# A change to a kernel

A Trainium2 kernel in raw Bass. Each change is traced through the code before it is run; then its result is given, and at the end why.

## The inputs

The reference program's inputs, by name, type and shape:

~~~text
L0_attn_x: float32 [2, 1024, 256]
L0_attn_Wq: float32 [256, 256]
L0_attn_bq: float32 [256]
L0_attn_Wk: float32 [256, 64]
L0_attn_bk: float32 [64]
L0_attn_Wv: float32 [256, 64]
L0_attn_bv: float32 [64]
L0_attn_Wo: float32 [256, 256]
L0_attn_bo: float32 [256]
L0_ffn_w_gate: int8 [256, 1024]
L0_ffn_w_up: int8 [256, 1024]
L0_ffn_w_down: int8 [1024, 256]
L0_ffn_s_gate: float32 [1024]
L0_ffn_s_up: float32 [1024]
L0_ffn_s_down: float32 [256]
L1_attn_Wq: float32 [256, 2048]
L1_attn_Wk: float32 [256, 2048]
L1_attn_Wv: float32 [256, 2048]
L1_attn_Wa: float32 [256, 16]
L1_attn_ba: float32 [16]
L1_attn_Wb: float32 [256, 16]
L1_attn_bb: float32 [16]
L1_attn_Wg: float32 [256, 2048]
L1_attn_Wo: float32 [2048, 256]
L1_attn_conv_q_w: float32 [2048, 1, 4]
L1_attn_conv_q_b: float32 [2048]
L1_attn_conv_k_w: float32 [2048, 1, 4]
L1_attn_conv_k_b: float32 [2048]
L1_attn_conv_v_w: float32 [2048, 1, 4]
L1_attn_conv_v_b: float32 [2048]
L1_attn_ln_w: float32 [128]
L1_attn_ln_b: float32 [128]
L1_ffn_up_weight: float32 [1024, 256]
L1_ffn_down_weight: float32 [256, 1024]
L1_ffn_up_scale: float32 [1024]
L1_ffn_down_scale: float32 [256]
L1_ffn_output_scale: float32 [1]
~~~

## The kernel

This version passes the check below. Parts that the changes do not touch are left out, as marked.

~~~python
from contextlib import ExitStack, contextmanager
import numpy as np
import concourse.bass as bass
from concourse import mybir
F32 = mybir.dt.float32
BF16 = mybir.dt.bfloat16
ALU = mybir.AluOpType
ACT = mybir.ActivationFunctionType
AX = mybir.AxisListType
B, T, E = 2, 1024, 256
P = 128
NT = B * T // P
TB = T // P
KE = E // P
TOK = B * T
HQ, HKV, D = 32, 8, 8
G = HQ // HKV
BIG = -1.0e30
HALF = 512
EPS = 1e-5
@contextmanager
def phase(nc):
    before = nc.snapshot_sems()
# ... lines 24 to 27 left out
class Loop:
    def __init__(self):
        self.i = 0
    def at(self, n, per):
        return n + self.i * per
def load_and_project(nc, ps, x_tok, cst, dram, w, later):
    with phase(nc) as ctx:
        sb = lambda n, s, d=F32: ctx.enter_context(nc.sbuf_tensor(n, s, d))
        sem = lambda n: nc.alloc_semaphore(n)
        xT = sb("p_xT", [P, KE, TOK])
# ... lines 38 to 51 left out
        ident, v_aug = cst["ident"], cst["v_aug"]
        x_in, w_in = sem("p_x_in"), sem("p_w_in")
# ... lines 54 to 58 left out
        low, stored = sem("p_low"), [sem("p_stored0"), sem("p_stored1")]
# ... lines 60 to 203 left out
def attention(nc, ps, y_tok, cst, dram):
    with phase(nc) as ctx:
        sb = lambda n, s, d=F32: ctx.enter_context(nc.sbuf_tensor(n, s, d))
        sem = lambda n: nc.alloc_semaphore(n)
        ident, identb, neg_qk, neg_kq, v_aug = (cst[n] for n in ("ident", "identb", "neg_qk", "neg_kq", "v_aug"))
# ... lines 209 to 226 left out
        high, rest, mid, rest2, low = (sem(f"a_{n}") for n in ("high", "rest", "mid", "rest2", "low"))
# ... lines 228 to 289 left out
        def _(sp):
            lp = Loop()
            def load(dst_q, dst_k, u, arrived):
                b, kv = u // HKV, u % HKV
                for j in range(len(Q_PARTS)):
                    sp.dma_start(dst_q[j * D:(j + 1) * D, :, :],
                                 dram["q"][Q_PARTS[j], bass.ds(kv * (G * D), G * D), bass.ds(b * T, T)]
                                 .rearrange("(g d) t -> d g t", d=D)).then_inc(arrived, 16)
                    sp.dma_start(dst_k[j * D:(j + 1) * D, :],
                                 dram["k"][K_PARTS[j], bass.ds(kv * D, D), bass.ds(b * T, T)]).then_inc(arrived, 16)
# ... lines 300 to 358 left out
        def _(pe):
            lp = Loop()
            n_item, n_step, n_pv, n_out = [0], [0], [0], [0]
            def item(it):
                kind, u, g, x = it
                p, bank = u % 2, S1 + n_item[0] % 2
# ... lines 365 to 379 left out
            def scores(u, s):
                j, g = s // G, s % G
                p, bank = u % 2, ST + 2 * (s % 2)
# ... lines 383 to 398 left out
            def products(u, j, half):
                p = u % 2
                first = half == 0 or j * P >= HALF
# ... lines 402 to 437 left out
        def _(act):
# ... lines 439 to 441 left out
            def exponentials(u, s):
# ... lines 443 to 447 left out
                bank = ST + 2 * (s % 2)
# ... lines 449 to 464 left out
        def _(dve):
# ... lines 466 to 469 left out
            def item(it):
                kind, u, g, x = it
                p, bank = u % 2, S1 + n_item[0] % 2
# ... lines 473 to 509 left out
class Norm:
    def __init__(self, nc, ctx, name, x_tok, cst):
        sb = lambda n, s, d=F32: ctx.enter_context(nc.sbuf_tensor(f"{name}_{n}", s, d))
        sem = lambda n: nc.alloc_semaphore(f"{name}_{n}")
        self.nc, self.x, self.pow_half = nc, x_tok, cst["pow_half"]
        self.tmp, self.st = sb("tmp", [P, BT, E]), sb("st", [P, BT, 6])
        self.mv, self.rs = sb("mv", [P, 2, BT, 2]), sb("rs", [P, 2, 2, BT])
        self.chain, self.links = sem("chain"), 0
        self.stats, self.eps_in, self.rstd, self.done = sem("stats"), sem("eps_in"), sem("rstd"), sem("normed")
    def link(self, dve, ins):
        self.links += 1
        ins.then_inc(self.chain, 1)
        dve.wait_ge(self.chain, self.links)
    def residual(self, dve, n, acc, scale, freed):
        nc, xs = self.nc, self.x[:, n * BT:(n + 1) * BT, :]
        if scale is None:
            ins = nc.vector.tensor_tensor(xs, acc, xs, ALU.add)
        else:
            self.link(dve, nc.vector.tensor_tensor(self.tmp[:], acc, scale.unsqueeze(1).to_broadcast([P, BT, E]), ALU.mult))
            ins = nc.vector.tensor_tensor(xs, self.tmp[:], xs, ALU.add)
# ... lines 530 to 559 left out
def output_projection(nc, ps, x_tok, y_tok, cst, w):
    with phase(nc) as ctx:
        sb = lambda n, s, d=F32: ctx.enter_context(nc.sbuf_tensor(n, s, d))
        sem = lambda n: nc.alloc_semaphore(n)
        yT = sb("o_yT", [P, 2, KE, HALF])
        wo, bo = sb("o_wo", [P, KE, E]), sb("o_bo", [P, E])
        w_in, biased = sem("o_w_in"), sem("o_biased")
        turned, evacuated, projected, freed = sem("o_turned"), sem("o_evacuated"), sem("o_projected"), sem("o_freed")
        norm = Norm(nc, ctx, "o", x_tok, cst)
        ident = cst["ident"]
# ... lines 570 to 625 left out
class Weights:
    def __init__(self, nc, ctx, t, w):
        sb = lambda n, s, d=F32: ctx.enter_context(nc.sbuf_tensor(f"{t}_{n}", s, d))
        self.t, self.w, self.n_up = t, w, w["up"].shape[0]
        self.arrived, self.count = ctx.enter_context(nc.semaphore(f"{t}_w_in")), 0
# ... lines 631 to 642 left out
        for dst, src in loads:
            sp.dma_start(dst, src).then_inc(self.arrived, 16)
        self.count = 16 * len(loads)
def feed_forward(nc, ps, x_tok, cst, w, gated, out=None):
    t, NU = w.t, w.n_up
    with phase(nc) as ctx:
        sb = lambda n, s, d=F32: ctx.enter_context(nc.sbuf_tensor(f"{t}_{n}", s, d))
        sem = lambda n: nc.alloc_semaphore(f"{t}_{n}")
        xT, x_rest = sb("xT", [P, KE, HALF]), sb("x_rest", [P, KE, HALF])
# ... lines 652 to 662 left out
        ident = cst["ident"]
# ... lines 664 to 716 left out
        def _(act):
# ... lines 718 to 721 left out
            def high_x(n):
# ... lines 723 to 727 left out
                for k in range(KE):
# ... lines 729 to 731 left out
                    nc.scalar.activation(xp[:, n % 2, 0, k, :], xT[:, k, :], ACT.Copy).then_inc(x_high, 1)
# ... lines 733 to 749 left out
            for n in range(BLK):
                for c in range(NC):
# ... lines 752 to 757 left out
                    if gated:
                        nc.scalar.activation(h1[:, m % 2], ps[:, UP + 2 * (m % 2), :], ACT.Silu, scale=w.up_scale[:, 0, c:c + 1]).then_inc(act_done, 1)
                    else:
                        nc.scalar.activation(h[:, m % DEEP], ps[:, UP + 2 * (m % 2), :], ACT.Relu, scale=w.up_scale[:, 0, c:c + 1]).then_inc(h_ready, 1)
# ... lines 762 to 777 left out
        def _(dve):
            dve.wait_ge(w.arrived, w.count)
            if not gated:
                nc.vector.tensor_scalar(wu[:, 0], w.up[:, 0], 0.0, None, ALU.is_lt).then_inc(neg, 1)
                nc.vector.tensor_scalar(wd[:], w.down, 0.0, None, ALU.is_lt).then_inc(neg, 1)
                nc.vector.tensor_scalar(w.down_scale[:], w.down_scale[:], w.out_scale[:, 0:1], None, ALU.mult).then_inc(folded, 1)
# ... lines 784 to 786 left out
            def rest_x(n):
                for k in range(KE):
# ... lines 789 to 791 left out
                    nc.vector.tensor_tensor(x_rest[:, k, :], xT[:, k, :], xp[:, n % 2, 0, k, :], ALU.subtract).then_inc(x_left, 1)
# ... lines 793 to 805 left out
            def low(m):
# ... lines 807 to 815 left out
            for n in range(BLK):
                for c in range(NC):
                    m = n * NC + c
                    if gated:
# ... lines 820 to 822 left out
                        nc.vector.scalar_tensor_tensor(h[:, m % DEEP], ps[:, UP + 2 * (m % 2) + 1, :], w.up_scale[:, 1, c:c + 1],
                                                       h1[:, m % 2], ALU.mult, ALU.mult).then_inc(h_ready, 1)
# ... lines 825 to 846 left out
            close(BLK - 1)
            norm.statistics(dve, BLK - 1, freed)
            norm.normalise(dve, BLK - 1)
H, DK = 16, 128
# ... lines 851 to 858 stand in the diff
    bias = np.stack([g[f"L1_attn_conv_{n}_b"].reshape(H, DK) for n in "kqv"])
    par = np.concatenate([conv.transpose(1, 2, 0, 3).reshape(H, DK, 12), bias.transpose(1, 2, 0),
                          np.zeros((H, DK, 1), np.float32)], 2)
    rows, cols = np.arange(P)[:, None], np.arange(P)[None, :]
# ... lines 863 to 887 stand in the diff
        logits, zs, mags, exps, lns, las, chain = (sem(n) for n in ("logits", "zs", "mags", "exps", "lns", "las", "chain"))
        sums, decays, ones_made = sem("sums"), sem("decays"), sem("ones_made")
        ident, upto, above, below = cst["ident"], cst["upto"], cst["above"], cst["below"]
        NG = NT // 4 * KE
        block = ctx.enter_context(nc.Block())
        by_unit = lambda t: t.rearrange("p (b c) h -> p b h c", b=B)
        @block.sync
# ... lines 895 to 900 stand in the diff
        @block.tensor
        def _(pe):
            for g in range(NG):
# ... lines 904 to 911 left out
            pe.wait_ge(w_in, 32)
            for n in range(NT):
                for k in range(KE):
# ... lines 915 to 920 stand in the diff
            for n, m in enumerate((above, upto, below, ones)):
                nc.tensor.matmul(ps[:, 4 + n, 0:HUNITS * TB], m[:], flat, start=True, stop=True).then_inc(sums, 1)
        @block.scalar
        def _(act):
            for g in range(0, NG, 2):
                act.wait_ge(turned, g + 1)
# ... lines 927 to 933 stand in the diff
            for n in range(4):
                nc.scalar.activation(gl[:, n, :], ps[:, 4 + n, 0:HUNITS * TB], ACT.Exp).then_inc(decays, 1)
        @block.vector
        def _(dve):
            n = [0]
            def link(ins):
                n[0] += 1
                ins.then_inc(chain, 1)
                dve.wait_ge(chain, n[0])
            for g in range(1, NG, 2):
                dve.wait_ge(turned, g + 1)
                nc.vector.tensor_copy(xT[:, g % KE, g // KE * HALF:(g // KE + 1) * HALF], ps[:, g % 2, :]).then_inc(out_d, 1)
            dve.wait_ge(w_in, 32)
            dve.wait_ge(logits, 1)
            nc.vector.tensor_tensor(z[:], ps[:, 2, :].rearrange("p (n h) -> p n h", h=2 * H),
                                    bab[:].unsqueeze(1).to_broadcast([P, NT, 2 * H]), ALU.add).then_inc(zs, 1)
            dve.wait_ge(zs, 1)
            nc.vector.scalar_tensor_tensor(mag[:], z[:, :, 0:H], -1.0, z[:, :, 0:H], ALU.mult, ALU.max).then_inc(mags, 1)
            dve.wait_ge(exps, 2)
# ... lines 953 to 998 stand in the diff
        tn = sb("tn", [64, TB, 64])
        y2 = sb("y2", [P, TB, 64])
        tt = two("tt", [P, TB, P])
# ... lines 1002 to 1004 left out
        o_g = two("o_g", [P, T])
        st6, mv, ve, rs = sb("st6", [P, 2, TB, 6]), sb("mv", [P, TB, 2]), sb("ve", [P, TB]), sb("rs", [P, TB])
        c_in, c_made = nc.alloc_semaphore("d_c_in"), nc.alloc_semaphore("d_c_made")
# ... lines 1008 to 1024 stand in the diff
        PROJ, RING, INV, KS, QS = 0, 2, 4, 6, 7
        LV = 2 * len(LEVELS)
        LOOPED = (HUNITS - 4) // 2
# ... lines 1028 to 1046 stand in the diff
        late += [(PLACES["turn_v"], ("v_turn", 0)), (PLACES["turn_v"] + 0.01, ("v_turn", 1)), (PLACES["turn_k"], ("k_turn", 0)), (PLACES["turn_k"] + 0.001, ("k_turn", 1))]
        scan = spread([("scan", c, k) for c in range(TB) for k in range(3)], PLACES["scan"], PLACES["scan_end"])
        post = [(PLACES["stats"], ("stats",))] + spread([("norm", 0), ("norm", 1)], PLACES["norm"], PLACES["norm"] + 0.02)
        post += spread([("o_turn", 0), ("o_turn", 1)], PLACES["turn_o"], PLACES["turn_o"] + 0.03)
# ... lines 1051 to 1056 left out
        class Engine:
# ... lines 1058 to 1060 left out
            def wait(self, name, n, k):
                s, count, start = SEM[name]
                self.eng.wait_ge(s, self.lp.at(n * count + k + start, 2 * count))
            def passed(self):
                self.eng.sem_inc(past[self.eng], 1)
            def walk(self, do):
                def steps(lst, base):
                    for n, s in lst:
                        if s[0] in do:
                            do[s[0]](n, n + base, *s[1:])
                steps([(0, s) for _, s in sorted(early)], 0)
                steps(stage((0, late), (1, early)), 0)
                steps(stage((0, scan), (1, late), (2, early)), 0)
                with self.eng.Fori(0, LOOPED) as i:
                    self.lp.i = i
                    steps(stage((0, post), (1, scan), (2, late), (3, early)), i * 2)
                    steps(stage((1, post), (2, scan), (3, late), (4, early)), i * 2)
                self.lp.i = LOOPED - 1
                for parts in (((2, post), (3, scan), (4, late), (5, early)), ((3, post), (4, scan), (5, late)), ((4, post), (5, scan)), ((5, post),)):
                    steps(stage(*parts), 2 * (LOOPED - 1))
        inc = lambda ins, name: ins.then_inc(SEM[name][0], 1)
        @block.sync
        def _(sp):
# ... lines 1084 to 1090 stand in the diff
                             a["dw"][bass.ds(h, 1)].rearrange("o p k i d -> (o p) (k i d)")).then_inc(w_in[p], 16)
                sp.dma_start(par[p][:], a["dpar"][bass.ds(h, 1)].rearrange("o p n -> (o p) n")).then_inc(w_in[p], 16)
            def ahead(n, u):
                E_.wait("silu", n, 3)
                fetch(n % 2, u + 2)
            def fetch_gate(p, u):
                sp.dma_start(wg[p][:].rearrange("p k d -> p (k d)"),
                             a["dwg"][bass.ds(u % H, 1)].rearrange("o p k d -> (o p) (k d)")).then_inc(wg_in[p], 16)
            def ahead_gate(n, u):
                E_.wait("gproj", n, 2)
                fetch_gate(n % 2, u + 2)
            def fetch_wo(p, u):
                sp.dma_start(wo[p][:], a["wo1"].rearrange("(h p) n -> h p n", p=P)[bass.ds(u % H, 1)].rearrange("o p n -> (o p) n")).then_inc(wo_in[p], 16)
# ... lines 1104 to 1122 stand in the diff
            for n in range(2, 4):
                ahead_wo(n, HUNITS - 6 + n)
        @block.gpsimd
# ... lines 1126 to 1173 stand in the diff
            W = E_.wait
            pe.sem_inc(SEM["pw"][0], 2 * TB)
            pe.sem_inc(SEM["o_turned"][0], 4)
            pe.sem_inc(SEM["outp"][0], 8)
            def ring(reader):
                n = len(E_.ring)
                if n >= 2:
                    W(*E_.ring[n - 2])
                E_.ring.append(reader)
                return RING + n % 2
            def proj(n, u, i, h):
                p = n % 2
                if i == 0 and h == 0:
                    pe.wait_ge(w_in[p], E_.lp.at(32 * (n // 2 + 1), 32))
# ... lines 1188 to 1195 left out
            def gate_(n, u, h):
                bank = ring(("graw", n, h + 1))
                if h == 0:
                    pe.wait_ge(wg_in[n % 2], E_.lp.at(16 * (n // 2 + 1), 16))
                for k in range(KE):
# ... lines 1201 to 1215 stand in the diff
                    last = nc.tensor.transpose(ps[:, bank, c * P:(c + 1) * P], kq[n % 2][:, 4 * j + c, 0, :], ident[:])
                inc(last, "k_turned")
            def v_turn(n, u, j):
                bank = ring(("v_tok", n, j + 1))
# ... lines 1220 to 1223 left out
            def packed(h, lhs, rhs):
                for c in range(h * TB // 2, (h + 1) * TB // 2):
                    for q in range(NQ):
                        r = slice(q * QB, (q + 1) * QB)
                        last = nc.tensor.matmul(ps[r, INV + h, c * QB:(c + 1) * QB], lhs(c, r), rhs[r, c, :], start=True, stop=True)
# ... lines 1229 to 1235 stand in the diff
                E_.passed()
                inc(packed(h, lambda c, r: ap[n % 2][r, c, 0, r], tp), "y")
            def z(n, u, l, h):
                W("ym", n, 2 * l + h + 1)
# ... lines 1240 to 1249 left out
            def z64(n, u):
# ... lines 1251 to 1265 left out
            def z128(n, u):
# ... lines 1267 to 1297 left out
                    inc(nc.tensor.matmul(ps[:, QS, 0:P], ap[p][:, c, 1, :], w_sb[:], start=True, stop=True), "pw")
            def o_turn(n, u, j):
                bank = ring(("affine", n, j + 1))
# ... lines 1301 to 1304 left out
            def out(n, u, q):
                bank = ring(("added", n, q + 1))
                if q == 0:
                    pe.wait_ge(wo_in[n % 2], E_.lp.at(16 * (n // 2 + 1), 16))
                W("gated", n, q // 2 + 1)
                for t in range(2):
# ... lines 1311 to 1317 stand in the diff
        def _(act):
            E_ = Engine(act)
            W = E_.wait
            def raw_(n, u, i, h):
# ... lines 1322 to 1325 left out
                inc(nc.scalar.activation(raw[i][:, c], ps[:, PROJ + h, :], ACT.Copy), "raw")
            def gate_(n, u, h):
                bank = RING + len(E_.ring) % 2
                E_.ring.append(0)
# ... lines 1330 to 1343 stand in the diff
            def v_turn(n, u, j):
                bank = RING + len(E_.ring) % 2
                E_.ring.append(0)
                W("v_turned", n, j + 1)
                W("pw", n - 2, TB)
                inc(nc.scalar.activation(vtok[n % 2][:, 4 * j:4 * j + 4, :].rearrange("p c d -> p (c d)"), ps[:, bank, :], ACT.Copy), "v_tok")
            def diag(n, u):
# ... lines 1351 to 1360 left out
            def z64(n, u):
# ... lines 1362 to 1366 left out
            def z128(n, u):
# ... lines 1368 to 1376 left out
            def o_turn(n, u, j):
                bank = RING + len(E_.ring) % 2
                E_.ring.append(0)
                W("o_turned", n, j + 1)
                W("gated", n - 1, j + 1)
                inc(nc.scalar.activation(o_aff[:, j * HALF:(j + 1) * HALF], ps[:, bank, :], ACT.Identity, bias=ln2[:, 1:2],
# ... lines 1383 to 1390 stand in the diff
            E_ = Engine(dve)
            W = E_.wait
            dve.sem_inc(SEM["o"][0], 1)
            dve.sem_inc(SEM["gated"][0], 4)
            dve.sem_inc(SEM["added"][0], 4)
            nc.vector.memset(ps[:, INV, :], 0.0).then_inc(c_made, 1)
            def conv(n, u, i, m):
                d, j = m + 1, 2 - m
                if m == 0:
# ... lines 1400 to 1428 stand in the diff
                W("k_turned", n, j + 1)
                inc(nc.vector.tensor_tensor(ktok[n % 2][:, 4 * j:4 * j + 4, :], ps[:, bank, :].rearrange("p (c d) -> p c d", d=P),
                                            ss[n % 2][:, S_BGC, 4 * j:4 * j + 4].unsqueeze(2).to_broadcast([P, 4, P]), ALU.mult), "k_tok")
            def v_turn(n, u, j):
# ... lines 1433 to 1439 stand in the diff
                    r = slice(q * QB, (q + 1) * QB)
                    inc(nc.vector.tensor_tensor(ttp[r, cs], ap[n % 2][r, cs, 0, r], first[r].unsqueeze(1).to_broadcast([QB, TB // 2, QB]),
                                                ALU.mult), "first")
                W("first", n, (h + 1) * NQ)
                inc(nc.vector.tensor_tensor(ttp[:, cs], ttp[:, cs], eye[:].unsqueeze(1).to_broadcast([P, TB // 2, QB]), ALU.add), "ttp0")
            def first_(n, u):
# ... lines 1446 to 1452 left out
                inc(nc.vector.tensor_tensor(ym[:, cs], half_of(h), low[:, l].unsqueeze(1).to_broadcast([P, TB // 2, QB]), ALU.mult), "ym")
# ... lines 1454 to 1456 left out
                inc(nc.vector.tensor_tensor(tp[:, cs], tp[:, cs], half_of(h), ALU.subtract), "tp")
# ... lines 1458 to 1461 left out
                inc(nc.vector.tensor_copy(ym[:], v), "ym")
# ... lines 1463 to 1465 left out
            def scan_(n, u, c, part):
# ... lines 1467 to 1471 left out
                elif part == 2:
                    if c < TB - 1:
# ... lines 1474 to 1476 left out
                        else:
                            ins = nc.vector.scalar_tensor_tensor(state[:], state[:], ss[p][:, S_GC, c:c + 1], ps[:, KS, 0:P], ALU.mult, ALU.add)
# ... lines 1479 to 1483 left out
                    else:
                        W("qs_out", n, c)
                        ins = nc.vector.tensor_tensor(o_sb[p][:, c, :], ps[:, QS, 0:P], os_[c % 2][:], ALU.add)
# ... lines 1487 to 1489 left out
            def stats(n, u):
# ... lines 1491 to 1506 left out
            def out(n, u, q):
                bank = RING + len(E_.ring) % 2
                E_.ring.append(0)
                xs = x_tok[:, bass.ds((u // H) * TB + 2 * q, 2), :]
# ... lines 1511 to 1519 stand in the diff
        norm = Norm(nc, ctx, "w", x_tok, cst)
        block = ctx.enter_context(nc.Block())
        @block.sync
        def _(sp):
# ... lines 1524 to 1532 left out
                if n >= 1:
                    norm.normalise(dve, n - 1)
            norm.normalise(dve, BLK - 1)
def delta_layer(nc, ps, x_tok, cst, a):
# ... lines 1537 to 1544 stand in the diff
    freqs = (np.float32(10000.0) ** (-(np.float32(2.0) * np.arange(D // 2, dtype=np.float32)) / np.float32(D))).astype(np.float32)
    theta = (pos * freqs[np.arange(P) % (D // 2)][:, None]).astype(np.float32)
    sign = np.where(np.arange(P) % D < D // 2, -1.0, 1.0).astype(np.float32)[:, None]
    return {
# ... lines 1549 to 1554 left out
def build(nc, a, out):
    ctx = ExitStack()
    with ctx:
        sb = lambda n, s, d=F32: ctx.enter_context(nc.sbuf_tensor(n, s, d))
        ps = ctx.enter_context(nc.psum_tensor("ps", [P, 8, HALF], F32))
        x_tok = sb("x_tok", [P, NT, E])
        cst = {"ident": sb("ident", [P, P]), "identb": sb("identb", [P, P], BF16), "neg_qk": sb("neg_qk", [P, P], BF16),
               "neg_kq": sb("neg_kq", [P, P], BF16), "pow_half": sb("pow_half", [P, 8]), "above": sb("above", [P, P]),
               "upto": sb("upto", [P, P]), "below": sb("below", [P, P])}
        scratch = {"x": a["x"].rearrange("(n p) c -> n p c", p=P),
                   "q": nc.dram_tensor("scratch_q", [3, HQ * D, TOK], BF16).ap(),
                   "k": nc.dram_tensor("scratch_k", [3, HKV * D, TOK], BF16).ap()}
        o = out.rearrange("(n p) c -> n p c", p=P)
        cst["in"], cst["in_n"] = ctx.enter_context(nc.semaphore("c_in")), 64
        made = ctx.enter_context(nc.semaphore("c_made"))
        with nc.Block() as block:
# ... lines 1571 to 1578 left out
            def _(dve):
                dve.wait_ge(cst["in"], cst["in_n"])
                nc.vector.tensor_copy(cst["identb"][:], cst["ident"][:]).then_inc(made, 1)
                nc.vector.tensor_scalar(cst["neg_qk"][:], cst["above"][:], BIG, None, ALU.mult).then_inc(made, 1)
                nc.vector.tensor_scalar(cst["neg_kq"][:], cst["upto"][:], -BIG, BIG, ALU.mult, ALU.add).then_inc(made, 1)
        first_ffn = ExitStack()
        w0 = Weights(nc, first_ffn, "g", {"up": a["f0_up"], "down": a["f0_down"], "up_scale": a["f0_us"], "down_scale": a["f0_ds"]})
        with ExitStack() as layer:
            cst["v_aug"] = layer.enter_context(nc.sbuf_tensor("v_aug", [P, NT, HKV, VW], F32))
            for name, shape in (("q1", [P, G, T]), ("k1", [P, T]), ("q2", [P, G, T]), ("k2", [P, T])):
                cst[name] = [layer.enter_context(nc.sbuf_tensor(f"{name}_{p}", shape, BF16)) for p in range(2)]
# ... lines 1590 to 1601 left out
        feed_forward(nc, ps, x_tok, cst, w1, False, out=o)
# ... lines 1603 to 1629 left out
~~~

## The check

Each version is built for the chip and then run in the instruction-level simulator with its race detector on. The run must end, and the outputs must be finite and agree with the reference within bounds. A version can fail by a data race, a semaphore race, a deadlock, NaN or inf, wrong values, a read of memory that it has not written, or a refusal by the build. The simulator fills memory that was never written with NaN and refuses most reads of bytes that still belong to an earlier tile. The race detector takes semaphore waits and drains, with what follows from them, as order. Queue order serves between TensorE's matmuls and transposes, except in the row-tile case below; on another engine it does not order a compute instruction's write after an earlier compute instruction's read, whatever the distance. It also counts as data races, when nothing orders them, two engines on one PSUM bank and 32-partition quadrant, reads included; two matmuls from different row tiles of one tiling mode into one bank and quadrant; and two Pool instructions in which different Q7 cores both read or both write the same 16 partitions, the cores being counted from each operand's start partition. A wait on an engine's compute instruction covers its earlier compute instructions. Most reads of SBUF or PSUM bytes last written under another tensor's name are refused, padding included.

## Change 1, to the kernel above

~~~diff
--- before.py
+++ after.py
@@ -851,8 +851,10 @@
 HUNITS = B * H
 QB = 32
 LEVELS = (2, 4, 8, 16)
-S_LA, S_BETA, S_NGEX, S_G, S_BGC, S_GC = range(6)
-NS = 6
+S_BETA, S_NGEX, S_G, S_BGC, S_GC = range(5)
+NS = 5
+KK = 1.0 / DK
+W1 = P + 1
 def delta_inputs(g):
     w = np.stack([g["L1_attn_" + n].reshape(KE, P, H, DK) for n in ("Wk", "Wq", "Wv", "Wg")])
     conv = np.stack([g[f"L1_attn_conv_{n}_w"].reshape(H, DK, 4) for n in "kqv"])
@@ -863,25 +865,24 @@
     r, c = np.arange(P)[:, None] % QB, np.arange(QB)[None, :]
     low = [((r // n) % 2 == 1) & (c // n == r // n - 1) for n in LEVELS]
     first = (r % 2 == 0) & (c == r + 1)
-    half = 0.5 * np.ones((1, 16), np.float32)
-    half[0, 0:4] = half[0, 12] = 0.5 * DK ** -0.5
     return {
         "dw": w[:3].transpose(3, 2, 1, 0, 4), "dwg": w[3].transpose(2, 1, 0, 3), "dpar": par, "wab": np.concatenate([g["L1_attn_Wa"], g["L1_attn_Wb"]], 1),
         "bab": np.concatenate([g["L1_attn_ba"], g["L1_attn_bb"]]), "ln": np.stack([g["L1_attn_ln_w"], g["L1_attn_ln_b"]], 1),
         "wo1": g["L1_attn_Wo"],
-        "c_half": half.astype(np.float32),
         "c_below": (rows > cols).astype(np.float32),
         "c_low": np.stack(low, 1).astype(np.float32),
         "c_first": -first.astype(np.float32),
         "c_eye": (r == c).astype(np.float32),
     }
-def delta_scalars(nc, ps, x_tok, xT, sc, cst, a):
+def delta_scalars(nc, ps, x_tok, xT, sc, cst, a, alpha_rows):
     with phase(nc) as ctx:
         sb = lambda n, s, d=F32: ctx.enter_context(nc.sbuf_tensor(f"e_{n}", s, d))
         sem = lambda n: nc.alloc_semaphore(f"e_{n}")
         wab, bab, ones = sb("wab", [P, KE, 2 * H]), sb("bab", [P, 2 * H]), sb("ones", [P, P])
         z, mag, em, ln1 = sb("z", [P, NT, 2 * H]), sb("mag", [P, NT, H]), sb("em", [P, NT, H]), sb("ln1", [P, NT, H])
-        eb, eb1 = sb("eb", [P, NT, H]), sb("eb1", [P, NT, H])
+        eb, eb1 = sb("eb", [P, NT, 2 * H]), sb("eb1", [P, NT, 2 * H])
+        al, alT = sb("al", [P, HUNITS * TB]), sb("alT", [P, 2, P])
+        al_made, al_turned, al_out, al_stored = sem("al_made"), sem("al_turned"), sem("al_out"), sem("al_stored")
         gl = sb("gl", [P, 4, HUNITS * TB])
         la = sb("la", [P, HUNITS, TB])
         w_in, turned, out_a, out_d = sem("w_in"), sem("turned"), sem("out_a"), sem("out_d")
@@ -895,6 +896,9 @@
         def _(sp):
             sp.dma_start(wab[:], a["wab"].rearrange("(k p) n -> p k n", p=P)).then_inc(w_in, 16)
             sp.dma_start(bab[:], a["bab"].partition_broadcast(P)).then_inc(w_in, 16)
+            sp.wait_ge(al_out, 2)
+            sp.dma_start(alpha_rows.rearrange("(j p) t -> p j t", p=P), alT[:]).then_inc(al_stored, 16)
+            sp.wait_ge(al_stored, 16)
         @block.gpsimd
         def _(pool):
             nc.gpsimd.memset(ones[:], 1.0).then_inc(ones_made, 1)
@@ -915,6 +919,9 @@
                     last = nc.tensor.matmul(ps[:, 2, n * 2 * H:(n + 1) * 2 * H], xT[:, k, n * P:(n + 1) * P], wab[:, k, :],
                                             start=(k == 0), stop=(k == KE - 1))
             last.then_inc(logits, 1)
+            pe.wait_ge(al_made, B)
+            for j in range(2):
+                nc.tensor.transpose(ps[:, 3, j * P:(j + 1) * P], al[:, j * P:(j + 1) * P], ident[:]).then_inc(al_turned, 1)
             pe.wait_ge(las, B)
             pe.wait_ge(ones_made, 1)
             flat = la[:].rearrange("p u c -> p (u c)")
@@ -927,7 +934,7 @@
                 nc.scalar.activation(xT[:, g % KE, g // KE * HALF:(g // KE + 1) * HALF], ps[:, g % 2, :], ACT.Copy).then_inc(out_a, 1)
             act.wait_ge(mags, 1)
             nc.scalar.activation(em[:], mag[:], ACT.Exp, scale=-1.0).then_inc(exps, 1)
-            nc.scalar.activation(eb[:], z[:, :, H:2 * H], ACT.Exp, scale=-1.0).then_inc(exps, 1)
+            nc.scalar.activation(eb[:], z[:], ACT.Exp, scale=-1.0).then_inc(exps, 1)
             act.wait_ge(exps, 1)
             nc.scalar.activation(ln1[:], em[:], ACT.Ln, bias=1.0).then_inc(lns, 1)
             act.wait_ge(sums, 4)
@@ -953,46 +960,49 @@
             link(nc.vector.tensor_scalar(eb1[:], eb[:], 1.0, None, ALU.add))
             link(nc.vector.reciprocal(eb[:], eb1[:]))
             for b in range(B):
-                link(nc.vector.tensor_copy(sc[:, b * H:(b + 1) * H, S_BETA, :], by_unit(eb[:])[:, b]))
+                nc.vector.tensor_copy(al[:].rearrange("p (u c) -> p u c", c=TB)[:, b * H:(b + 1) * H, :], by_unit(eb[:, :, 0:H])[:, b]).then_inc(al_made, 1)
+            for b in range(B):
+                link(nc.vector.tensor_scalar(sc[:, b * H:(b + 1) * H, S_BETA, :], by_unit(eb[:, :, H:2 * H])[:, b], KK, None, ALU.mult))
             dve.wait_ge(lns, 1)
             for b in range(B):
                 nc.vector.scalar_tensor_tensor(la[:, b * H:(b + 1) * H, :], by_unit(z[:, :, 0:H])[:, b], 0.0, by_unit(ln1[:])[:, b],
                                                ALU.min, ALU.subtract).then_inc(las, 1)
             dve.wait_ge(las, B)
-            link(nc.vector.tensor_copy(sc[:, :, S_LA, :], la[:]))
+            for j in range(2):
+                dve.wait_ge(al_turned, j + 1)
+                nc.vector.tensor_copy(alT[:, j, :], ps[:, 3, j * P:(j + 1) * P]).then_inc(al_out, 1)
             dve.wait_ge(decays, 4)
             u = lambda t: t.rearrange("p (u c) -> p u c", c=TB)
-            link(nc.vector.tensor_scalar(sc[:, :, S_NGEX, :], u(gl[:, 0]), -1.0, None, ALU.mult))
-            link(nc.vector.tensor_copy(sc[:, :, S_G, :], u(gl[:, 1])))
-            link(nc.vector.tensor_tensor(sc[:, :, S_BGC, :], u(gl[:, 2]), sc[:, :, S_BETA, :], ALU.mult))
+            link(nc.vector.tensor_scalar(sc[:, :, S_NGEX, :], u(gl[:, 0]), -KK, None, ALU.mult))
+            link(nc.vector.tensor_scalar(sc[:, :, S_G, :], u(gl[:, 1]), KK, None, ALU.mult))
+            link(nc.vector.scalar_tensor_tensor(sc[:, :, S_BGC, :], u(gl[:, 2]), 1.0 / KK, sc[:, :, S_BETA, :], ALU.mult, ALU.mult))
             link(nc.vector.tensor_copy(sc[:, :, S_GC, :], u(gl[:, 3])))
 PLACES = {
-    "load": 0.0427, "first_proj": 0.04, "proj_step": 0.25, "second_half": 0.0727, "tap": 0.1516, "conv": 0.1646, "conv_step": 0.04, "tanh": 0.25,
+    "load": 0.0427, "first_proj": 0.04, "proj_step": 0.25, "second_half": 0.0727, "tap": 0.1516, "conv": 0.1646, "conv_step": 0.04,
     "silu_end": 0.0906, "pair_end": 0.2877, "mask_0": 0.26, "mask_1": 0.4215, "inverse": 0.44, "join": 0.75, "join_end": 0.9848,
     "gate": 0.5, "gate_end": 0.8, "turn_v": 0.7624, "turn_k": 0.99,
     "scan": 0.0, "scan_end": 0.988,
     "stats": 0.0013, "norm": 0.0973, "turn_o": 0.1226, "out": 0.2, "out_end": 0.3676,
 }
-def delta_heads(nc, ps, x_tok, xT, sc, cst, a):
+def delta_heads(nc, ps, x_tok, xT, sc, cst, a, alpha_rows):
     with phase(nc) as ctx:
         sb = lambda n, s, d=F32: ctx.enter_context(nc.sbuf_tensor(f"d_{n}", s, d))
         two = lambda n, s: [sb(f"{n}{p}", s) for p in range(2)]
         SEM = {}
         def sem(name, count, start=0):
             SEM[name] = (nc.alloc_semaphore("d_" + name), count, start)
-        ident, identb, neg_kq, upto, below = (cst[n] for n in ("ident", "identb", "neg_kq", "upto", "below"))
-        half, low, first, eye = sb("half", [P, 16]), sb("low", [P, len(LEVELS), QB]), sb("first", [P, QB]), sb("eye", [P, QB])
+        ident = cst["ident"]
+        low, first, eye = sb("low", [P, len(LEVELS), QB]), sb("first", [P, QB]), sb("eye", [P, QB])
         ln, ln2 = sb("ln", [P, 2]), sb("ln2", [P, 2])
         w, wg = two("w", [P, KE, 3, DK]), two("wg", [P, KE, DK])
         wo = two("wo", [P, E])
-        par, par2 = two("par", [P, 16]), two("par2_", [P, 16])
+        par = two("par", [P, 16])
         ss = two("ss", [P, NS, TB])
-        raw, acc, th = ([sb(f"{n}{i}", [P, T]) for i in range(3)] for n in ("raw", "acc", "th"))
+        raw, acc = ([sb(f"{n}{i}", [P, T]) for i in range(3)] for n in ("raw", "acc"))
         kq = two("kq", [P, TB, 2, P])
         vT = sb("vT", [P, T])
         gate = two("gate", [P, T])
-        seg = two("seg", [P, P])
-        dec = two("dec", [P, P + 1])
+        abc, eyeb, dec = two("abc", [P, TB, W1]), sb("eyeb", [P, TB, W1]), sb("dec", [P, TB, W1])
         ap = two("ap", [P, TB, 2, P])
         ktok, vtok = two("ktok", [P, TB, P]), two("vtok", [P, TB, P])
         tp, ttp, ym = (sb(n, [P, TB, QB]) for n in ("tp", "ttp", "ym"))
@@ -1008,17 +1018,18 @@
         w_in = [nc.alloc_semaphore(f"d_w_in{p}") for p in range(2)]
         wg_in = [nc.alloc_semaphore(f"d_wg_in{p}") for p in range(2)]
         wo_in = [nc.alloc_semaphore(f"d_wo_in{p}") for p in range(2)]
+        al_in = [nc.alloc_semaphore(f"d_al_in{p}") for p in range(2)]
         past = {eng: nc.alloc_semaphore(f"d_past{n}") for n, eng in enumerate((nc.tensor, nc.vector, nc.gpsimd))}
         for name, count, start in (
-                ("proj", 6, 0), ("gproj", 2, 0), ("pair", 8, 0), ("k_turned", 2, 0), ("v_turned", 2, 0), ("y", 9, 0), ("z", 9, 0), ("y2", 1, 0),
+                ("proj", 6, 0), ("gproj", 2, 0), ("pair", 4, 0), ("k_turned", 2, 0), ("v_turned", 2, 0), ("y", 9, 0), ("z", 9, 0), ("y2", 1, 0),
                 ("z2", 1, 0), ("ks", 7, 0), ("qs", 7, 0), ("w", 8, 0), ("pw", 8, 16), ("s", 7, 0),
                 ("o_turned", 2, 4), ("outp", 4, 8),
-                ("raw", 6, 0), ("graw", 2, 0), ("tanh", 3, 0), ("dec", 8, 0), ("v_tok", 2, 0), ("diag", 6, 0), ("off64", 3, 0), ("off128", 1, 0),
+                ("raw", 6, 0), ("graw", 2, 0), ("silu", 3, 0), ("v_tok", 2, 0), ("diag", 6, 0), ("off64", 3, 0), ("off128", 1, 0),
                 ("qs_out", 7, 0), ("w_out", 8, 0), ("affine", 2, 0),
-                ("conv", 9, 0), ("silu", 3, 0), ("ap", 8, 0), ("ap_a", 8, 0), ("k_tok", 2, 0), ("tp", 9, 0), ("ttp", 8, 0), ("ym", 9, 0),
+                ("conv", 9, 0), ("dec", 1, 0), ("ap", 4, 0), ("k_tok", 2, 0), ("tp", 9, 0), ("ttp", 8, 0), ("ym", 9, 0),
                 ("first", 8, 0), ("ttp0", 2, 0), ("y2_out", 1, 0), ("r", 7, 0), ("state", 7, 0), ("o", 8, 1), ("stats", 8, 0), ("mv", 1, 0), ("normed", 2, 0),
                 ("gated", 2, 4), ("added", 4, 4),
-                ("par", 1, 0), ("ss", 1, 0), ("tap", 3, 0), ("seg", 8, 0),
+                ("ss", 1, 0), ("eyeb", 1, 0), ("tap", 3, 0),
                 ("ve", 1, 0), ("rs", 1, 0)):
             sem(name, count, start)
         block = ctx.enter_context(nc.Block())
@@ -1028,19 +1039,18 @@
         NQ = P // QB
         def spread(steps, t0, t1):
             return [(t0 + (t1 - t0) * n / len(steps), s) for n, s in enumerate(steps)]
-        early = [(PLACES["load"], ("load",))]
+        early = []
         for i in range(3):
             t0 = PLACES["first_proj"] + PLACES["proj_step"] * i
             early += [(t0, ("proj", i, 0)), (t0 + 0.001, ("raw", i, 0)), (t0 + PLACES["second_half"], ("proj", i, 1)), (t0 + PLACES["second_half"] + 0.001, ("raw", i, 1)),
                       (t0 + PLACES["tap"], ("tap", i))]
             early += [(t0 + PLACES["conv"] + PLACES["conv_step"] * m, ("conv", i, m)) for m in range(3)]
-            early += [(t0 + PLACES["tanh"], ("tanh", i))]
         inverse = [("first",)]
         for l in range(len(LEVELS)):
             inverse += [("level", l)]
         joined = [("diag",), ("y64",), ("z64",), ("y128",), ("z128",)]
-        late = spread([("scalars",), ("silu", 0), ("silu", 1), ("silu", 2)], 0.0, PLACES["silu_end"])
-        late += spread([(k, c) for c in range(TB) for k in ("seg", "pair")], PLACES["silu_end"], PLACES["pair_end"])
+        late = spread([("scalars",), ("silu", 0), ("silu", 1), ("silu", 2), ("decay",)], 0.0, PLACES["silu_end"])
+        late += spread([("pair", m) for m in range(TB // 2)], PLACES["silu_end"], PLACES["pair_end"])
         late += spread(inverse, PLACES["inverse"], PLACES["join"]) + spread(joined, PLACES["join"], PLACES["join_end"])
         late += [(PLACES["mask_0"], ("mask", 0)), (PLACES["mask_1"], ("mask", 1))]
         late += spread([("gate", 0), ("gate", 1)], PLACES["gate"], PLACES["gate_end"])
@@ -1084,7 +1094,6 @@
             E_ = Engine(sp)
             for dst, name in ((low, "c_low"), (first, "c_first"), (eye, "c_eye"), (ln, "ln")):
                 sp.dma_start(dst[:], a[name]).then_inc(c_in, 16)
-            sp.dma_start(half[:], a["c_half"].rearrange("o n -> (o n)").partition_broadcast(P)).then_inc(c_in, 16)
             def fetch(p, u):
                 h = u % H
                 sp.dma_start(w[p][:].rearrange("p k i d -> p (k i d)"),
@@ -1104,19 +1113,26 @@
             def ahead_wo(n, u):
                 E_.wait("outp", n, 4)
                 fetch_wo(n % 2, u + 2)
+            def fetch_alpha(p, u):
+                sp.dma_start(abc[p][:, :, 1:], alpha_rows[bass.ds(u * TB, TB), :].partition_broadcast(P)).then_inc(al_in[p], 16)
+            def ahead_alpha(n, u):
+                E_.wait("dec", n, 1)
+                fetch_alpha(n % 2, u + 2)
             fetch(0, 0)
             fetch(1, 1)
             for p in range(2):
+                fetch_alpha(p, p)
                 fetch_gate(p, p)
                 fetch_wo(p, p)
-            ahead(0, 0)
-            ahead_gate(0, 0)
-            ahead(1, 1)
-            ahead_gate(1, 1)
+            for n in range(2):
+                ahead(n, n)
+                ahead_alpha(n, n)
+                ahead_gate(n, n)
             with sp.Fori(0, LOOPED) as i:
                 E_.lp.i = i
                 for n in range(2):
                     ahead(n + 2, i * 2 + n + 2)
+                    ahead_alpha(n + 2, i * 2 + n + 2)
                     ahead_wo(n, i * 2 + n)
                     ahead_gate(n + 2, i * 2 + n + 2)
             E_.lp.i = LOOPED - 1
@@ -1126,48 +1142,41 @@
         def _(pool):
             E_ = Engine(pool)
             W = E_.wait
-            def load(n, u):
-                p = n % 2
-                pool.wait_ge(w_in[p], E_.lp.at(32 * (n // 2 + 1), 32))
-                if n >= 2:
-                    W("conv", n - 2, 9)
-                inc(nc.gpsimd.tensor_tensor(par2[p][:], par[p][:], half[:], ALU.mult), "par")
             def scalars(n, u):
                 p = n % 2
                 W("pw", n - 2, TB)
                 inc(nc.gpsimd.tensor_copy(ss[p][:], sc[:, bass.ds(u, 1)].rearrange("p o k c -> p (o k) c")), "ss")
+                W("ss", n, 1)
+                if n >= 1:
+                    W("dec", n - 1, 1)
+                inc(nc.gpsimd.tensor_tensor(eyeb[:, :, 1:], ident[:].unsqueeze(1).to_broadcast([P, TB, P]),
+                                            ss[p][:, S_BETA, :].unsqueeze(2).to_broadcast([P, TB, P]), ALU.mult), "eyeb")
             def tap(n, u, i):
-                W("par", n, 1)
+                p = n % 2
+                if i == 0:
+                    pool.wait_ge(w_in[p], E_.lp.at(32 * (n // 2 + 1), 32))
                 W("raw", n, 2 * i + 2)
                 if n >= 1:
                     W("silu", n - 1, i + 1)
                 E_.passed()
-                inc(nc.gpsimd.tensor_scalar(acc[i][:], raw[i][:], par2[n % 2][:, 4 * i + 3:4 * i + 4],
-                                            par2[n % 2][:, 12 + i:13 + i], ALU.mult, ALU.add), "tap")
-            def segs(n, u, c):
-                if c == 0:
-                    W("ss", n, 1)
-                if c >= 2:
-                    W("pair", n, c - 1)
-                elif n >= 1:
-                    W("pair", n - 1, TB + c - 1)
-                E_.passed()
-                inc(nc.gpsimd.tensor_scalar(seg[c % 2][:], below[:], ss[n % 2][:, S_LA, c:c + 1], None, ALU.mult), "seg")
+                inc(nc.gpsimd.tensor_scalar(acc[i][:], raw[i][:], par[p][:, 4 * i + 3:4 * i + 4],
+                                            par[p][:, 12 + i:13 + i], ALU.mult, ALU.add), "tap")
             def stats(n, u):
                 W("mv", n, 1)
                 E_.passed()
-                inc(nc.gpsimd.tensor_scalar(ve[:], mv[:, :, 1], EPS, None, ALU.add), "ve")
+                inc(nc.gpsimd.tensor_scalar(ve[:], mv[:, :, 1], EPS * KK, None, ALU.add), "ve")
                 W("ve", n, 1)
                 inc(nc.gpsimd.tensor_tensor(rs[:], ve[:], cst["pow_half"][:, 0:TB], ALU.pow), "rs")
                 W("rs", n, 1)
             for p in range(2):
-                nc.gpsimd.memset(dec[p][:, 0:1], 0.0).then_inc(c_made, 1)
+                nc.gpsimd.memset(abc[p][:, :, 0:1], 0.0).then_inc(c_made, 1)
                 nc.gpsimd.memset(tt[p][:], 0.0).then_inc(c_made, 1)
             nc.gpsimd.memset(tn[:], 0.0).then_inc(c_made, 1)
-            pool.wait_ge(c_in, 80)
+            nc.gpsimd.memset(eyeb[:, :, 0:1], 0.0).then_inc(c_made, 1)
+            pool.wait_ge(c_in, 64)
             nc.gpsimd.tensor_scalar(ln2[:], ln[:], 0.5, None, ALU.mult).then_inc(c_made, 1)
-            pool.wait_ge(c_made, 7)
-            E_.walk({"load": load, "scalars": scalars, "tap": tap, "seg": segs, "stats": stats})
+            pool.wait_ge(c_made, 8)
+            E_.walk({"scalars": scalars, "tap": tap, "stats": stats})
         @block.tensor
         def _(pe):
             E_ = Engine(pe)
@@ -1201,15 +1210,14 @@
                     last = nc.tensor.matmul(ps[:, bank, :], wg[n % 2][:, k, :], xT[:, k, bass.ds((u // H) * T + h * HALF, HALF)],
                                             start=(k == 0), stop=(k == KE - 1))
                 inc(last, "gproj")
-            def pair(n, u, c):
-                bank = ring(("ap", n, c + 1))
-                if c == 0:
+            def pair(n, u, m):
+                bank = ring(("ap", n, m + 1))
+                if m == 0:
                     W("silu", n, 2)
-                kqc = kq[n % 2][:, c]
-                nc.tensor.matmul(ps[:, bank, 0:2 * P], kqc[:, 0, :], kqc.rearrange("p i t -> p (i t)"), start=True, stop=True)
-                W("seg", n, c + 1)
-                nc.tensor.matmul(ps[:, bank, 2 * P:3 * P], seg[c % 2][:], upto[:], start=True, stop=False)
-                inc(nc.tensor.matmul(ps[:, bank, 2 * P:3 * P], identb[:], neg_kq[:], start=False, stop=True), "pair")
+                for i in range(2):
+                    kqc = kq[n % 2][:, 2 * m + i]
+                    last = nc.tensor.matmul(ps[:, bank, 2 * i * P:2 * (i + 1) * P], kqc[:, 0, :], kqc.rearrange("p i t -> p (i t)"), start=True, stop=True)
+                inc(last, "pair")
             def k_turn(n, u, j):
                 bank = ring(("k_tok", n, j + 1))
                 for c in range(4):
@@ -1229,7 +1237,7 @@
                 return last
             def y(n, u, l, h):
                 if l == 0 and h == 0:
-                    W("ap", n, TB)
+                    W("ap", n, TB // 2)
                     if n >= 1:
                         W("off128", n - 1, 1)
                 W("tp", n, max(1, 2 * l + h))
@@ -1311,7 +1319,7 @@
                     last = nc.tensor.matmul(ps[:, bank, t * E:(t + 1) * E], o_g[n % 2][:, (2 * q + t) * P:(2 * q + t + 1) * P], wo[n % 2][:],
                                             start=True, stop=True)
                 inc(last, "outp")
-            pe.wait_ge(c_made, 7)
+            pe.wait_ge(c_made, 8)
             E_.walk({"proj": proj, "gate": gate_, "pair": pair, "k_turn": k_turn, "v_turn": v_turn, "y": y, "z": z, "y64": y64, "z64": z64,
                      "y128": y128, "z128": z128, "scan": scan_, "o_turn": o_turn, "out": out})
         @block.scalar
@@ -1330,14 +1338,18 @@
                 W("gproj", n, h + 1)
                 W("gated", n - 2, 2)
                 inc(nc.scalar.activation(gate[n % 2][:, h * HALF:(h + 1) * HALF], ps[:, bank, :], ACT.Tanh, scale=0.5), "graw")
-            def tanh(n, u, i):
+            def silu(n, u, i):
                 W("conv", n, 3 * i + 3)
-                if n >= 1:
-                    W("silu", n - 1, i + 1)
-                inc(nc.scalar.activation(th[i][:], acc[i][:], ACT.Tanh, scale=(float(DK) ** 0.5 if i == 0 else 1.0)), "tanh")
-            def pair(n, u, c):
-                W("pair", n, c + 1)
-                inc(nc.scalar.activation(dec[c % 2][:, 1:P + 1], ps[:, RING + len(E_.ring) % 2, 2 * P:3 * P], ACT.Exp), "dec")
+                if i == 0:
+                    W("pw", n - 2, TB)
+                if i == 2:
+                    if n >= 1:
+                        W("v_turned", n - 1, 2)
+                    dst, src = vT[:], acc[i][:]
+                else:
+                    dst, src = kq[n % 2][:, :, i, :], acc[i][:].rearrange("p (c t) -> p c t", t=P)
+                inc(nc.scalar.activation(dst, src, ACT.Silu), "silu")
+            def pair(n, u, m):
                 E_.ring.append(0)
             def k_turn(n, u, j):
                 E_.ring.append(0)
@@ -1383,8 +1395,9 @@
                                          scale=ln2[:, 0:1]), "affine")
             def out(n, u, q):
                 E_.ring.append(0)
-            act.wait_ge(c_made, 7)
-            E_.walk({"raw": raw_, "gate": gate_, "tanh": tanh, "pair": pair, "k_turn": k_turn, "v_turn": v_turn, "diag": diag, "z64": z64, "z128": z128,
+            nc.scalar.preload_act_table(ACT.Silu)
+            act.wait_ge(c_made, 8)
+            E_.walk({"raw": raw_, "gate": gate_, "silu": silu, "pair": pair, "k_turn": k_turn, "v_turn": v_turn, "diag": diag, "z64": z64, "z128": z128,
                      "scan": scan_, "o_turn": o_turn, "out": out})
         @block.vector
         def _(dve):
@@ -1400,29 +1413,24 @@
                     W("tap", n, i + 1)
                 else:
                     W("conv", n, 3 * i + m)
-                inc(nc.vector.scalar_tensor_tensor(acc[i][:, d:T], raw[i][:, 0:T - d], par2[n % 2][:, 4 * i + j:4 * i + j + 1],
+                inc(nc.vector.scalar_tensor_tensor(acc[i][:, d:T], raw[i][:, 0:T - d], par[n % 2][:, 4 * i + j:4 * i + j + 1],
                                                    acc[i][:, d:T], ALU.mult, ALU.add), "conv")
             def gate_(n, u, h):
                 E_.ring.append(0)
-            def silu(n, u, i):
-                W("tanh", n, i + 1)
-                if i == 0:
-                    W("pw", n - 2, TB)
-                if i == 2:
-                    if n >= 1:
-                        W("v_turned", n - 1, 2)
-                    dst, t_, a_ = vT[:], th[i][:], acc[i][:]
-                else:
-                    dst = kq[n % 2][:, :, i, :]
-                    t_, a_ = (v[i][:].rearrange("p (c t) -> p c t", t=P) for v in (th, acc))
-                inc(nc.vector.scalar_tensor_tensor(dst, t_, 1.0, a_, ALU.add, ALU.mult), "silu")
-            def pair(n, u, c):
+            def decay(n, u):
+                dve.wait_ge(al_in[n % 2], E_.lp.at(16 * (n // 2 + 1), 16))
+                W("eyeb", n, 1)
+                flat = lambda t: t[:].rearrange("p c t -> p (c t)")
+                inc(nc.vector.tensor_tensor_scan(flat(dec), flat(abc[n % 2]), flat(eyeb), 0.0, ALU.mult, ALU.add), "dec")
+            def pair(n, u, m):
                 bank = RING + len(E_.ring) % 2
                 E_.ring.append(0)
-                W("dec", n, c + 1)
-                beta = ss[n % 2][:, S_BETA, c:c + 1]
-                inc(nc.vector.scalar_tensor_tensor(ap[n % 2][:, c, 0, :], ps[:, bank, 0:P], beta, dec[c % 2][:, 0:P], ALU.mult, ALU.mult), "ap_a")
-                inc(nc.vector.scalar_tensor_tensor(ap[n % 2][:, c, 1, :], ps[:, bank, P:2 * P], beta, dec[c % 2][:, 1:P + 1], ALU.mult, ALU.mult), "ap")
+                W("pair", n, m + 1)
+                if m == 0:
+                    W("dec", n, 1)
+                d = dec[:, 2 * m:2 * m + 2, 0:P]
+                both = bass.AP(d.tensor, d.offset, [[TB * W1, P], [W1, 2], [1, 2], [1, P]])
+                inc(nc.vector.tensor_tensor(ap[n % 2][:, 2 * m:2 * m + 2], ps[:, bank, :].rearrange("p (c i t) -> p c i t", c=2, i=2), both, ALU.mult), "ap")
             def k_turn(n, u, j):
                 bank = RING + len(E_.ring) % 2
                 E_.ring.append(0)
@@ -1433,7 +1441,7 @@
                 E_.ring.append(0)
             def mask(n, u, h):
                 cs = slice(h * TB // 2, (h + 1) * TB // 2)
-                W("ap_a", n, (h + 1) * TB // 2)
+                W("ap", n, (h + 1) * TB // 4)
                 if n >= 1:
                     W("off128", n - 1, 1)
                 for q in range(NQ):
@@ -1511,9 +1519,9 @@
                 W("outp", n, q + 1)
                 W("added", n - 1, q + 1)
                 inc(nc.vector.tensor_tensor(xs, xs, ps[:, bank, :].rearrange("p (i c) -> p i c", c=E), ALU.add), "added")
-            dve.wait_ge(c_made, 7)
-            dve.wait_ge(c_in, 80)
-            E_.walk({"conv": conv, "gate": gate_, "silu": silu, "pair": pair, "k_turn": k_turn, "v_turn": v_turn, "mask": mask, "first": first_, "y": y, "z": z,
+            dve.wait_ge(c_made, 8)
+            dve.wait_ge(c_in, 64)
+            E_.walk({"conv": conv, "gate": gate_, "decay": decay, "pair": pair, "k_turn": k_turn, "v_turn": v_turn, "mask": mask, "first": first_, "y": y, "z": z,
                      "y64": y64, "y128": y128, "scan": scan_, "stats": stats, "norm": norm, "o_turn": o_turn, "out": out})
 def closing_norm(nc, x_tok, cst, later):
     with phase(nc) as ctx:
@@ -1537,8 +1545,9 @@
     with ExitStack() as ctx:
         sb = lambda n, s: ctx.enter_context(nc.sbuf_tensor(n, s, F32))
         xT, sc = sb("x1T", [P, KE, TOK]), sb("sc", [P, HUNITS, NS, TB])
-        delta_scalars(nc, ps, x_tok, xT, sc, cst, a)
-        delta_heads(nc, ps, x_tok, xT, sc, cst, a)
+        alpha_rows = nc.dram_tensor("scratch_alpha", [HUNITS * TB, P], F32).ap()
+        delta_scalars(nc, ps, x_tok, xT, sc, cst, a, alpha_rows)
+        delta_heads(nc, ps, x_tok, xT, sc, cst, a, alpha_rows)
 def constants():
     rows, cols = np.arange(P)[:, None], np.arange(P)[None, :]
     pos = np.arange(1, T + 1, dtype=np.float32)[None, :]
~~~

### Trace

1. Hunks in order.
- Constants: `S_LA` goes, `NS = 5`, `KK = 1/128`, `W1 = 129`.
- Inputs: `c_half` goes.
- `delta_scalars`: `eb`/`eb1` widen to 2H; new `al`, `alT`, four `al_*` semaphores; a store to `alpha_rows`; two PE transposes into PSUM bank 3; two DVE copies out; `sc` rescaled by KK.
- `delta_heads` buffers: `half`, `th`, `par2`, `seg` go; `abc` (two), `eyeb`, one `dec` of [P, 8, 129] come.
- Semaphores: `pair` and `ap` 8→4, `dec` 8→1, `silu` moves to ACT, `eyeb` new, `par`/`tanh`/`seg`/`ap_a` go; `c_in` 80→64, `c_made` 7→8.
- SP gains `fetch_alpha`; Pool loses `load` and `segs` and gains `eyeb`; DVE gains a scan `decay` and a four-dimensional `pair`.
- The DRAM tensor `scratch_alpha` is added.

2. Index removal. `ss` and `sc` both use `NS`, so the copy `ss[p][:] <- sc[:, u]` has equal shapes. The printed uses of `S_LA` are removed. Closed.

3. Alpha values. `eb` becomes 1/(1+exp(-z)) over all 32 columns; columns 0:16 go to `al`, columns 16:32 times KK to `S_BETA`. `link(reciprocal)` makes DVE wait for its chain count before the `al` copies. ACT writes `eb` before `exps` reaches 2, which DVE awaits. `al` is [P, 256], row index u*8+c, 32*8 = 256, so two 128-column transposes cover it. Closed.

4. Alpha through PSUM. PE:
`pe.wait_ge(al_made, B)`, then for j = 0, 1 `nc.tensor.transpose(ps[:, 3, j * P:(j + 1) * P], ...).then_inc(al_turned, 1)`.
DVE:
`dve.wait_ge(al_turned, j + 1)`, then `tensor_copy(alT[:, j, :], ps[:, 3, j * P:(j + 1) * P])`.
At j = 0, DVE passes once `al_turned` is 1. That covers transpose 0, writing bank 3 columns 0:128. Transpose 1 writes bank 3 columns 128:256 on all four quadrants, and its increment makes the count 2, which DVE awaits only before copy 1.

5. Question: does anything else order transpose 1 before copy 0? The DVE waits between the last `al` copy and copy 0 are its `chain` links, `lns` and `las`. `chain` and `las` are DVE increments; `lns` comes from ACT, which has waited on `turned`, `mags` and `exps`, none later than PE's first loop and DVE. No edge leads from transpose 1. The other direction is open too: PE waits for no copy between its two transposes.
Thus PE writes and DVE reads one bank and the same quadrants unordered. The Trainium skill's PSUM page says such accesses collide even at different columns and must be guarded by bank and quadrant, not by address. The intervening DVE work probably lets transpose 1 finish in time, but that is elapsed time, not an order. The check counts this as a data race. Finding.

6. Rest of that phase. SP waits `al_out >= 2`, stores `alT`, then waits `al_stored >= 16`, so DRAM rows are complete before the next phase. Neither PE nor DVE waits in a cycle: PE needs `al_made` then `las`, and DVE produces both before waiting on `al_turned`. Closed.

7. Constant counts. `c_in`: four DMAs, 64. `c_made`: two `abc`, two `tt`, `tn`, `eyeb`, `ln2`, plus the DVE bank memset, 8. Closed.

8. `abc` reuse. Column 0 comes from the Pool memset, columns 1: from DMA; disjoint bytes. `fetch_alpha` for u+2 follows `E_.wait("dec", n, 1)`, so the scan has finished reading. `al_in[p]` target for n = 0 is 16, n = 2 is 32, and each loop pass adds 16. The last looped fetch, i = 13, n = 1, asks for unit 31 of 32. Closed.

9. `eyeb` and `ss`. Pool writes `eyeb` for n after `W("dec", n - 1, 1)`. `ss` two units back: the earlier `eyeb` read precedes `dec` n-2, which Pool awaited in scalars n-1. For that read, closed by that wait; the other readers of `ss` are behind `W("pw", n - 2, TB)`.

10. Single `dec`. Question: can scan n overwrite `dec` while pair n-1 on DVE still reads it? Queue order does not suffice for DVE. `mask(n-1, 1)` waits `W("ap", n-1, 4)`, and 2*8//4 = 4 is the full count; it is in late n-1, before `decay` n. Mask 0 awaits 2, covering chunks 0 to 3. Closed.

11. `ap`, `kq` and `acc` reuse. `silu` on ACT waits `pw` n-2; PE `pair` waits `silu` 2; DVE waits `pair`; the chain reaches the write of `ap`. `tap` n waits `silu` n-1 before overwriting `acc`. `par` is refetched after `silu` 3, which follows `conv` 9; the first reader, `tap` i = 0, waits `w_in`. Closed.

12. Operands and numbers. The hand-built `both` is [1032, P], [129, 2], [1, 2], [1, 128]: partitions in dim 0 only, in bounds, one PSUM input in the multiply. The scan resets at column 0, where both inputs are 0, and gives beta times the alpha product, with windows 0 and 1 for the strict and inclusive parts. Scaling: k·k grows by 128 and is met by KK; outputs shrink by sqrt(128), so variance shrinks by 128 and `EPS * KK` matches. Closed.

13. Space. Heads lose 64+12288+128+1024+1032+1024+64 = 15624 bytes and gain 8256+4128+4128 = 16512, a net 888. The full total cannot be formed. The builder's `preload_act_table` has no printed definition; nothing is concluded from it.

14. Weighing. The one fault found is the shared bank 3 in `delta_scalars`: transpose 1 against copy 0, unordered on every run and met before the heads begin. Everything traced in the heads closes. The forecast is a data race on a PSUM bank; the residual doubt is a build refusal.

Verdict before the run: it fails with a data race (chance of passing: 8 in 100).

### Result

The version failed with a data race.

~~~text
PsumBankConflict: PSUM bank conflict (core 0): DVE READ(ps) and the earlier PE WRITE(ps) both use PSUM bank 3, partitions 0-31, and nothing orders them: the earlier instruction is PE instruction #4514 and engine DVE is only synchronized with PE instructions through #4513.
Prior Instruction I-5601 :  PE Matmult out=[dt.float32@ps_set+1664:[[4096, 128], [1, 128]]] in=[dt.float32@ident_set:[[128, 128], [1, 128]], dt.float32@e_al_set+128:[[256, 128], [1, 128]]] start_tensor_calc=True stop_tensor_calc=True is_transpose=True tile_size=(128, 128) tile_position=(0, 0)  update:S[e_al_turned]++1
Current Instruction I-5659 : DVE TensorCopy wait:S[e_al_turned]>=1 out=[dt.float32@e_alT_set:[[256, 128], [1, 128]]] in=[dt.float32@ps_set+1536:[[4096, 128], [1, 128]]]  update:S[e_al_out]++1
~~~

## Trying a fix

Step 5 already found this fault. PE instruction #4514, I-5601, is transpose 1, writing bank 3 from element 1664; I-5659 is copy 0, reading from 1536 after `al_turned` 1, which covers only #4513. A repair can make copy 0 await both transposes.

~~~diff
--- before.py
+++ after.py
@@ -970,5 +970,5 @@
             dve.wait_ge(las, B)
             for j in range(2):
-                dve.wait_ge(al_turned, j + 1)
+                dve.wait_ge(al_turned, 2)
                 nc.vector.tensor_copy(alT[:, j, :], ps[:, 3, j * P:(j + 1) * P]).then_inc(al_out, 1)
             dve.wait_ge(decays, 4)
~~~

With the count at 2, both transposes are complete before DVE reads bank 3, and PE uses banks 4 to 7 next, so neither copy meets a PE write. PE needs only `al_made` to reach 2, so no cycle arises; counts and space stay. The remaining risk is a second fault in the heads, which this early stop hid: the scan, the hand-built `both`, the alpha loads or numerical bounds. The trace closes those parts, which leaves the forecast favourable. Chance of passing: 77 in 100.

The patched version passed the check.

The pass confirms that copy 0 now waits for both transposes, and that the checked version runs to the end within bounds; the patched version was not run on a chip. The patch cures the fault. It gives up only the overlap of copy 0 with transpose 1, which the shared bank forbids. "PE needs only `al_made` to reach 2" holds for the transposes; the matmuls behind them also wait for `las` and `ones_made`, still without a cycle.

## Why change 1 failed

The deciding rule, in the message and on the Trainium skill's PSUM page, is that PSUM is guarded by bank and quadrant. Before the change, no printed line of this phase used bank 3.

On a chip, an actual overlap raises `PSUM_COLLISION` and can return wrong data. Whether the DVE work before copy 0 always leaves transpose 1 time to finish is not settled (not run).

The trace in hindsight. Step 5 decided it, and the message confirms the exact pair. The doubt about a build refusal is settled: the version built and ran as far as this race. The trace named no second fault, and the pass of the patched version fits its closures of the heads in the simulator. Steps 9 to 11 lean on the order that `stage` produces, whose body is not printed.

To carry over. When several TensorE writes into one PSUM bank are drained piecewise by another engine, check that every read and every write on the same quadrants are ordered, whichever of them comes first. The first read waits for the last write, or each later write waits for the reads before it. A wait for the write of its own columns alone is not enough.
